# A change to a kernel

A Trainium2 kernel in raw Bass. Each change is traced through the code before it is run; then its result is given, and at the end why.

## The inputs

From the reference program:

~~~python
kernel_name = 'mk_gnn_resnorm_d2_gnn_r16_b51d02'
~~~

The reference program's inputs, by name, type and shape:

~~~text
x: float32 [6250, 32]
src: int32 [106250]
dst: int32 [106250]
edge_attr_3: float32 [106250, 3]
edge_weight: float32 [106250]
edge_weight1: float32 [106250, 1]
L0_gnn_Wl: float32 [3, 32, 256]
L0_gnn_bl: float32 [3, 256]
L0_gnn_Wr: float32 [3, 32, 256]
L0_gnn_br: float32 [3, 256]
L0_gnn_att: float32 [3, 8, 32]
L0_gnn_conv_bias: float32 [3, 32]
L0_gnn_bn_gamma: float32 [3, 32]
L0_gnn_bn_beta: float32 [3, 32]
L1_gnn_w1: float32 [1, 64]
L1_gnn_b1: float32 [64]
L1_gnn_w2: float32 [64, 384]
L1_gnn_b2: float32 [384]
~~~

## The kernel

This version passes the check below. Parts that the changes do not touch are left out, as marked.

~~~python
import itertools
from contextlib import ExitStack
from math import pi, sqrt
import concourse.bass as bass
import numpy as np
from concourse import mybir
P = 128
N, C, H, LAYERS, E = 6250, 32, 8, 3, 106250
BLOCKS = -(-N // P)
NB = 4 * -(-BLOCKS // 4)
PAIR = 2 * P
PAIRS = -(-E // PAIR)
ROWS = PAIRS + 1
S6 = 6
BODIES = 8
GS = S6 * BODIES
NBODIES = 2 * -(-(PAIRS + BLOCKS - 1) // (2 * S6))
GROUPS = -(-NBODIES // BODIES)
LASTB = NBODIES - (GROUPS - 1) * BODIES
NS = NBODIES * S6
NSP = -(-NS // P) * P
KQ = NSP // P
J = 3
CH = 16
CW = J * PAIR
C1 = C + 1
HC = H * C
AGG = H * C1 + H
ZW = HC + H
BIG = 1.0e30
NOWHERE = 8192
NSLOPE = 0.2
EPS = 1e-5
SELF = NB // 2
ZS = SELF + NS
QS = NS // J + SELF
AGGS = NS + GROUPS + 1
NUMBERS = NS + 2
LAG = 3
AHEAD = 8
WIDE = 8 + 8 * 5
ALU = mybir.AluOpType
ACT = mybir.ActivationFunctionType
AX = mybir.AxisListType
F32, BF16, I32 = mybir.dt.float32, mybir.dt.bfloat16, mybir.dt.int32
F32R = mybir.dt.float32r
def steps_of(l, g, i, s):
    return l * NS + (g * BODIES + i) * S6 + s
def pin(engine, count):
    return count if isinstance(count, int) else engine.snap(count)
def gatv2_program(nc, x, src, dst, edge_w, edge_v, Wl, bl, Wr, br, att, conv_bias, gamma, beta,
                  w1, b1, w2, b2, out):
    ctx = ExitStack()
    with ctx:
        def sb(name, shape, dt=F32):
            return ctx.enter_context(nc.sbuf_tensor(name, shape, dt))
        def sem(name):
            return ctx.enter_context(nc.semaphore(name))
        def dram(name, shape, dt=F32):
            return nc.dram_tensor(name, shape, dt, kind="Internal").ap()
        table = dram("table", (P * BLOCKS, 3 * C))
        table1 = dram("table1", (P * BLOCKS, WIDE))
        keys = dram("keys", (1, NSP * PAIR + 2))
        dlocs = dram("dlocs", (1, NSP * PAIR), BF16)
        flags = dram("flags", (P, GROUPS, 3 * CW + 1), BF16)
        w_rows = dram("w_rows", (1, NSP * PAIR))
        v_edges = dram("v_edges", (P, NSP * 2 * 3))
        xn = sb("xn", [P, NB, C])
        hn = sb("hn", [P, NB, C])
        x4 = sb("x4", [P, NB, 2, 2 * C], BF16)
        acc = sb("acc", [P, NB, AGG])
        self_l = sb("self_l", [P, NB, H])
        brow = sb("brow", [1, (NBODIES + 2) * 8], I32)
        srci = sb("srci", [P, NSP, 2], I32)
        ndloc = sb("ndloc", [P, NSP, 2])
        laste = sb("laste", [P, NSP, 2])
# ... lines 77 to 92 left out
        bt = sb("bt", [P, LAYERS, C])
        idx = sb("idx", [P, 2 * S6, 2], I32)
        xg = sb("xg", [P, S6, 2, P + C])
        xs = sb("xs", [P, 2, GS, 2, C1])
        dr = sb("dr", [P, S6, PAIR], BF16)
        oht = sb("oht", [P, S6, PAIR], BF16)
# ... lines 99 to 130 left out
        psum = ctx.enter_context(nc.psum_tensor("psum", [P, 8, 512], F32))
        def z_ps(r, lo=0, hi=ZW):
            return psum[:, 2 * r:2 * r + 2, lo:hi]
        def sums_ps(r):
            return psum[:, 6 + r, 0:9 * C].rearrange("p (g t) -> p g t", t=9)
        def xt_ps(r):
            return psum[:, 4 + r, :]
        def agg_ps(r):
            return psum[:, 6 + r, 0:AGG]
        lt_ps = psum[:, 0:2, :].rearrange("p a b -> p (a b)")[:, 0:CW]
        def tp_ps(j):
            return psum[:, (2, 3, 7)[j], 0:PAIR]
        def carver(flat):
            at = [0]
            def carve(shape, dt=F32, parts=P):
                n = int(np.prod(shape))
                a = flat[0:parts, at[0]:at[0] + (n if dt != BF16 else n // 2)]
                at[0] += n if dt != BF16 else n // 2
                assert at[0] <= flat.shape[1], at
                a = a if dt == F32 else a.bitcast(dt)
                if len(shape) == 1:
                    return a
                names = "abcd"[:len(shape)]
                return a.rearrange(f"p ({' '.join(names)}) -> p {' '.join(names)}", **dict(zip(names, shape)))
            return carve
        in_acc = carver(acc[:].rearrange("p a b -> p (a b)"))
        in_xs = carver(xs[:].rearrange("p a b c d -> p (a b c d)"))
        LANE = ROWS * PAIR // P
        dsti = in_acc([LANE], I32)
# ... lines 160 to 194 left out
        HELD = 96
        feat = xg
        vec = in_l1([NSP, 2, 3])
        unit = in_l1([NS, 2, 5])
        norm = in_l1([2, NS, 2])
        acc1 = in_l1([NB, C])
        wide = xs[:].rearrange("p a b c d -> p (a b c d)")[:, 2560:2560 + NB * WIDE].rearrange("p (b c) -> p b c", b=NB)
        wb = at[0:64].rearrange("p a b -> p (a b)").rearrange("p (s e) -> p s e", s=S6)
        rp = in_l1([C])
# ... lines 204 to 210 left out
        w2e = lg[:].rearrange("p k c h -> p (k c h)")[:, 0:384]
        pb = xs[:].rearrange("p a b c d -> p (a b c d)")[:, 0:S6 * 768].rearrange("p (a e i x) -> p a e i x", a=S6, e=2, i=3)
        w2raw = xs[:].rearrange("p a b c d -> p (a b c d)")[0:65, 2048:2048 + 384]
        w1c = sb("w1c", [64, 2])
# ... lines 215 to 230 left out
        gat = [sem(f"gat{s}") for s in range(S6)]
        drl = [sem(f"drl{h}") for h in range(2)]
        front_done = sem("front_done")
        xt_done = sem("xt_done")
        xs_done = sem("xs_done")
# ... lines 236 to 245 left out
        acc_done = sem("acc_done")
        idx_done = sem("idx_done")
        xw_done = sem("xw_done")
        fl_done = sem("fl_done")
# ... lines 250 to 306 left out
        def blocks_from(engine, t, j, n):
            regs = [engine.alloc_register(f"block{next(names)}") for _ in range(n)]
            engine.load(regs, brow[0:1, t * 8 + j:t * 8 + j + n] if isinstance(t, int) else brow[0:1, bass.ds(t * 8 + j, n)])
            return [engine.snap(r, donate=True, min_val=0, max_val=BLOCKS - 1) for r in regs]
        block = ctx.enter_context(nc.Block())
# ... lines 312 to 314 left out
        WEIGHT_LOADS = 18
        COUNTS, BOUNDS, MASKS, STEPS, SEQUENCES, FIELDS = range(1, 7)
        @block.sync
        def _(sp):
# ... lines 319 to 342 left out
            sp.dma_start(firstb[:], bass.AP(tensor=dlocs.tensor, offset=0,
                                            ap=[[0, H], [GS * PAIR, GROUPS]]),
                         allow_slow_non_contiguous=True).then_inc(s_kw, 16)
            for g in range(GROUPS + 2):
# ... lines 347 to 349 left out
                if g < GROUPS:
                    sp.dma_start(kwins[g % 2], bass.AP(tensor=keys.tensor, offset=g * GS * PAIR,
                                                       ap=[[CW, CH], [0, H], [1, CW + 2]])).then_inc(s_win[g % 2], 16)
            sp.wait_ge(s_ready, 1)
# ... lines 354 to 356 left out
            def load_places(l, g, i):
                for half in range(2):
                    n = steps_of(l, g, i, 3 * half)
                    k0 = (g * BODIES + i) * S6 + 3 * half
                    sp.wait_ge(oht_done, AHEAD + n - 3)
                    sp.dma_start(dr[:, 3 * half:3 * half + 3, :].rearrange("p s e -> p (s e)"),
                                 dlocs[0, bass.ds(k0 * PAIR, 3 * PAIR)].partition_broadcast(P)).then_inc(drl[half], 16)
            with sp.Fori(0, LAYERS) as l:
                sp.wait_ge(hl_new, l + 1)
# ... lines 366 to 377 left out
            sp.wait_ge(acc_done, AHEAD + LAYERS * AGGS + 1)
            sp.dma_start(hn[:, 0:BLOCKS, :], x).then_inc(x0_in, 16)
            sp.dma_start(vec.rearrange("p k e f -> p (k e f)"), v_edges).then_inc(v_in, 16)
            sp.dma_start(w2raw[0:64], w2).then_inc(v_in, 16)
            sp.dma_start(w2raw[64:65], b2.rearrange("(o k) -> o k", o=1)).then_inc(v_in, 16)
            sp.dma_start(w1c[:, 0:1], w1.rearrange("o q -> q o")).then_inc(v_in, 16)
            sp.dma_start(w1c[:, 1:2], b1.rearrange("(q o) -> q o", o=1)).then_inc(v_in, 16)
            sp.wait_ge(x_new, LAYERS + 2)
            sp.dma_start(table1.rearrange("(p b) c -> p b c", p=P), wide[:, 0:BLOCKS, :]).then_inc(tab_new, 16)
            with sp.Fori(0, NS // S6) as i:
                for half in range(2):
                    k0 = i * S6 + 3 * half
                    sp.wait_ge(hid_done, AHEAD + k0 - 3)
                    sp.dma_start(wb[:, 3 * half:3 * half + 3, :].rearrange("p s e -> p (s e)"),
                                 w_rows[0, bass.ds(k0 * PAIR, 3 * PAIR)].partition_broadcast(64)).then_inc(wbl[half], 16)
            sp.wait_ge(x_new, LAYERS + 3)
            sp.dma_start(out, xn[:, 0:BLOCKS, :]).then_inc(s_out, 16)
            sp.wait_ge(s_out, 16)
        @block.gpsimd
        def _(pool):
            io = dict(allow_small_or_imprecise_dtypes=True)
            nc.gpsimd.iota(iota_f[:], pattern=[[1, P]], base=0, channel_multiplier=0, **io).then_inc(s_iota, 1)
            nc.gpsimd.iota(iota_p[:], pattern=[[1, 1]], base=0, channel_multiplier=1, **io).then_inc(s_iota, 1)
            nc.gpsimd.iota(iota_k, pattern=[[1, NSP]], base=0, channel_multiplier=0, **io).then_inc(s_iota, 1)
            nc.gpsimd.iota(kcol, pattern=[[P, KQ]], base=0, channel_multiplier=1, **io).then_inc(s_iota, 1)
            nc.gpsimd.iota(iota_i, pattern=[[1, P]], base=0, channel_multiplier=0).then_inc(s_iota, 1)
            nc.gpsimd.iota(part_i[:, 0:1], pattern=[[1, 1]], base=0, channel_multiplier=1).then_inc(s_iota, 1)
            nc.gpsimd.memset(xg[:], 0.0)
            pool.wait_ge(s_set, STEPS)
            for table_rows, to, done in ((src, srow, s_rows), (dst, drow, s_rows), (edge_w, wrow, s_rows2), (edge_v, vrow, s_rows2)):
                for q in range(KQ):
                    nc.gpsimd.indirect_dma_start(
                        out=to[:, q, :], out_offset=None, in_=table_rows,
                        in_offset=bass.IndirectOffsetOnAxis(ap=tci[:, q:q + 1], axis=0)).then_inc(done, 16)
            def then():
                pool.sem_inc(passed, 1)
            def number(k, s):
                nc.gpsimd.tensor_copy(idx[:, s, :], srci[:, bass.ds(k, 1), :].rearrange("p o t -> p (o t)")).then_inc(idx_done, 1)
            rowsets = xs[:].rearrange("p g s q c -> p (g s) q c")
            def keep_rows(t, to, s):
                pool.wait_ge(gat[s], 32 * t + 32)
                then()
                nc.gpsimd.tensor_copy(to, xg[:, s, :, P:P + C]).then_inc(xs_done, 1)
            def attention_body(l, i, starts):
                k0 = i * 2 * S6
                for s in range(2 * S6):
                    pool.wait_ge(front_done, AHEAD + l * ZS + k0 + s + 1 - S6)
                    pool.wait_ge(xs_done, AHEAD + l * NS + k0 + s + 1 - S6)
                    pool.wait_ge(idx_done, AHEAD + l * NUMBERS + k0 + s + 1)
                    for t in range(2):
                        then()
                        nc.gpsimd.indirect_dma_start(
                            out=xg[:, s % S6, t, 2 * C:5 * C], out_offset=None, in_=table,
                            in_offset=bass.IndirectOffsetOnAxis(ap=idx[:, s, t:t + 1], axis=0)).then_inc(gat[s % S6], 16)
                        if t == 0 and (s >= LAG or not starts):
                            to = rowsets[:, bass.ds((k0 + (2 * GS + s - LAG)) % (2 * GS), 1), :, 0:C].rearrange("p o q c -> p (o q) c") \
                                if not starts else rowsets[:, s - LAG, :, 0:C]
                            keep_rows(l * NBODIES + i * 2 + (s - LAG) // S6, to, (s - LAG) % S6)
                    number(k0 + s + 2, (s + 2) % (2 * S6))
            def self_rows(l, m, block, r):
                pool.wait_ge(gb_done, AHEAD + l * SELF + m - 1)
                two = bass.ds(block, 2) if not isinstance(block, int) else slice(block, block + 2)
                nc.gpsimd.tensor_tensor(
                    xp[:, r].rearrange("p b (h c) -> p b h c", h=H),
                    xn[:, two, :].unsqueeze(2).to_broadcast([P, 2, H, C]),
                    gate[:, 3, two, :].unsqueeze(3).to_broadcast([P, 2, H, C]),
                    ALU.mult).then_inc(xp_done, 1)
            pool.sem_inc(xs_done, AHEAD)
            pool.sem_inc(idx_done, AHEAD)
            pool.sem_inc(xp_done, AHEAD)
            pool.wait_ge(s_seq, 96)
            pool.wait_ge(s_ready, 1)
            nc.gpsimd.memset(acc[:], 0.0).then_inc(acc_done, 1)
            with pool.Fori(0, LAYERS) as l:
                pool.wait_ge(x_new, l + 1)
                then()
                for s in range(2):
                    number(s, s)
                pool.wait_ge(tab_new, 48 * (l + 1))
                then()
                attention_body(l, 0, True)
                with pool.Fori(1, NBODIES // 2) as i:
                    attention_body(l, i, False)
                for s in range(S6 - LAG, S6):
                    keep_rows((l + 1) * NBODIES - 1, rowsets[:, (NS - S6 + s) % (2 * GS), :, 0:C], s)
                pool.wait_ge(f_g, l + 1)
                then()
                for r in range(2):
                    self_rows(l, r, 2 * r, r)
                with pool.Fori(1, SELF // 2) as i:
                    for r in range(2):
                        self_rows(l, i * 2 + r, i * 4 + 2 * r, r)
                pool.wait_ge(gb_done, AHEAD + (l + 1) * SELF)
                then()
                nc.gpsimd.memset(acc[:], 0.0).then_inc(acc_done, 1)
            def gather1(k, s):
                pool.wait_ge(pa_done, HELD + k + 1 - S6)
                pool.wait_ge(pb_done, HELD + k + 1 - S6)
                then()
                for e in range(2):
                    nc.gpsimd.indirect_dma_start(
                        out=feat[:, s, e, 8:8 + WIDE], out_offset=None, in_=table1,
                        in_offset=bass.IndirectOffsetOnAxis(ap=idx[:, s, e:e + 1], axis=0)).then_inc(gat[s], 16)
            def numbers1(k, half):
                nc.gpsimd.tensor_copy(idx[:, 3 * half:3 * half + 3, :], srci[:, bass.ds(k, 3), :]).then_inc(idx_done, 1)
            def cross(i, half, batch):
                for s in range(3 * half, 3 * half + 3):
                    pool.wait_ge(gat[s], 32 * LAYERS * NBODIES + 32 * i + 32)
                f5 = feat[:, 3 * half:3 * half + 3].rearrange("p s e f -> p (s e) f")[:, :, 16:56].rearrange("p n (i v) -> p n i v", i=5)
                unit5 = unit[:, bass.ds(i * S6 + 3 * half, 3)].rearrange("p s e i -> p (s e) i")
                r5 = lambda a: unit5[:, :, a:a + 3].unsqueeze(3).to_broadcast([P, 6, 3, 8])
                t1, t2 = (tq[:, k].rearrange("p n (i v) -> p n i v", i=3) for k in (1, 2))
                pool.wait_ge(q_done, HELD + batch)
                then()
                nc.gpsimd.tensor_tensor(t1, f5[:, :, 2:5], r5(1), ALU.mult).then_inc(t_done, 1)
                nc.gpsimd.tensor_tensor(t2, f5[:, :, 1:4], r5(2), ALU.mult).then_inc(t_done, 1)
                pool.wait_ge(t_done, HELD + 2 * batch + 2)
                pool.wait_ge(pb_done, HELD + i * S6 + 3 * half - 3)
                then()
                nc.gpsimd.tensor_tensor(gq[:, half, :, :, 8:16], t1, t2, ALU.subtract).then_inc(q_done, 1)
            def gathers1(i, half, batch, before):
                k = i * S6 + 3 * half
                pool.wait_ge(idx_done, AHEAD + LAYERS * NUMBERS + batch + 1)
                gather1(k, 3 * half)
                if before is not None:
                    cross(*before)
                for s in range(1, 3):
                    gather1(k + s, 3 * half + s)
            pool.wait_ge(tab_new, 48 * LAYERS + 16)
            pool.wait_ge(l1_go, 1)
            numbers1(0, 0)
            gathers1(0, 0, 0, None)
            numbers1(3, 1)
            with pool.Fori(0, NBODIES - 1) as i:
                gathers1(i, 1, 2 * i + 1, (i, 0, 2 * i))
                numbers1(i * S6 + S6, 0)
                gathers1(i + 1, 0, 2 * i + 2, (i, 1, 2 * i + 1))
                numbers1(i * S6 + S6 + 3, 1)
            gathers1(NBODIES - 1, 1, 2 * NBODIES - 1, (NBODIES - 1, 0, 2 * NBODIES - 2))
            cross(NBODIES - 1, 1, 2 * NBODIES - 1)
        @block.tensor
        def _(pe):
# ... lines 520 to 530 left out
            for r in range(2 * KQ):
                q, e = r // 2, slice((r % 2) * P, (r % 2) * P + P)
                if r >= 2:
                    pe.wait_ge(s_trc, r - 1)
                for f, rows in enumerate((srcf, dl, lastr)):
                    pe.transpose(psum[:, 4 + 2 * (r % 2), f * P:f * P + P], rows[:, q, e], ident[:])
                for f in range(3):
                    last = pe.transpose(psum[:, 5 + 2 * (r % 2), f * P:f * P + P],
                                        vrow.rearrange("p q (e f) -> p q e f", f=3)[:, q, e, f], ident[:])
                last.then_inc(s_tr, 1)
            pe.sem_inc(front_done, AHEAD)
            pe.sem_inc(z_done, AHEAD)
            pe.sem_inc(agg_done, AHEAD)
            pe.sem_inc(gt_done, AHEAD)
            pe.sem_inc(o_done, AHEAD)
            def front(zk, mk, s, gathered, b):
                r = s % 2
                pe.wait_ge(gat[s], gathered + 32)
                pe.wait_ge(xt_done, AHEAD + zk - 1)
                for e in range(2):
                    pe.transpose(xt_ps(r)[:, e * P:(e + 1) * P], xg[:, s, e, 0:P], ident[:])
                if isinstance(b, tuple):
                    b = blocks_from(pe, b[0], b[1], 1)[0]
                pe.wait_ge(oht_done, AHEAD + mk + 1)
                for part in range(2):
                    last = pe.matmul(xt_ps(r)[0:2 * C, 0:PAIR], x4[:, bass.ds(b, 1), part, :].rearrange("p o c -> p (o c)"),
                                     oht[:, s, :], start=(part == 0), stop=(part == 1))
                last.then_inc(front_done, 1)
            def zed(l, zn, r):
                pe.wait_ge(xt_done, AHEAD + zn + 1)
                pe.wait_ge(lin_done, AHEAD + zn - 1)
                for e in range(2):
                    out_z = z_ps(r)[:, e, :]
                    rows = xt[:, r, e * P:(e + 1) * P].bitcast(F32R)
                    pe.matmul(out_z, rows, wz_hi[:, bass.ds(l, 1), :].rearrange("p o z -> p (o z)").bitcast(F32R),
                              start=True, stop=False)
                    pe.matmul(out_z, rows, wz_lo[:, bass.ds(l, 1), :].rearrange("p o z -> p (o z)").bitcast(F32R),
                              start=False, stop=False)
                    last = pe.matmul(out_z, ones_b[:], bz[:, bass.ds(l, 1), :].rearrange("p o z -> p (o z)"),
                                     start=False, stop=True)
                last.then_inc(z_done, 1)
            def aggregate(m, added, s):
                r = s % 2
                pe.wait_ge(relu_done, AHEAD + m + 1)
                pe.wait_ge(pm_done, AHEAD + m + 1)
                pe.wait_ge(px_done, AHEAD + m + 1)
                pe.wait_ge(acc_done, AHEAD + added + 1)
                for e in range(2):
                    last = pe.matmul(agg_ps(r), oh[:, s % 3, e, :], px[:, s % 3, e, :], start=(e == 0), stop=(e == 1))
                last.then_inc(agg_done, 1)
            def pe_body(l, g, i, a, b, ends_group):
                k0 = (g * BODIES + i) * S6
                gathered = pin(pe, (l * NBODIES + g * BODIES + i) * 32)
                z0 = pin(pe, l * ZS + k0)
                m0 = pin(pe, l * NS + k0)
                added = pin(pe, l * AGGS + g - 1 + k0 - GS)
                fronts = min(S6, S6 - 4 if ends_group else S6) if a else 0
                at_blocks = blocks_from(pe, g * BODIES + i + 1, 0, fronts) if fronts else None
                for s in range(S6):
                    if s < fronts:
                        front(z0 + (s + 4), m0 + (s + 4), (s + 4) % S6, gathered + 32 * ((s + 4) // S6), at_blocks[s])
                    if b:
                        aggregate(m0 + (s - GS), added + s, s)
                    if a and (s + 2 < S6 or not ends_group):
                        zed(l, z0 + (s + 2), s % 2)
            def pe_group(l, g, a, b, n=BODIES):
                with pe.Fori(0, n - 1) as i:
                    pe_body(l, g, i, a, b, False)
                pe_body(l, g, n - 1, a, b, True)
            def early_fronts(l, g, steps):
                for s in steps:
                    front(l * ZS + g * GS + s, l * NS + g * GS + s, s, (l * NBODIES + g * BODIES) * 32, (g * BODIES, 2 + s))
            def pe_maxima(l, g, more):
                q = l * GROUPS + g
                pe.wait_ge(r_done, AHEAD + l * ZS + ((g + 1) * GS if more else NS))
                for k in range(2 * J):
                    last = pe.transpose(lt_ps[:, k * P:(k + 1) * P], lg[:, k].rearrange("p c h -> p (c h)"), ident[:])
# ... lines 608 to 626 left out
                if more:
                    zed(l, l * ZS + (g + 1) * GS, 0)
                    early_fronts(l, g + 1, (3,))
                    pe.wait_ge(c_mg, (q + 1) * J)
                    zed(l, l * ZS + (g + 1) * GS + 1, 1)
            def self_front(l, m, r):
                pe.wait_ge(xw_done, AHEAD + l * SELF + m + 1)
                pe.wait_ge(xt_done, AHEAD + l * ZS + NS + m - 1)
                for e in range(2):
                    last = pe.transpose(xt_ps(r)[:, e * P:(e + 1) * P], xw[:, r, e, :], ident[:])
                last.then_inc(front_done, 1)
            def transposed_sums(l, m, r):
                pe.wait_ge(gb_done, AHEAD + l * SELF + m + 1)
                pe.wait_ge(at_done, AHEAD + l * SELF + m - 1)
                for e in range(2):
                    for j in range(2):
                        last = pe.transpose(psum[:, 2 * r, e * HC + j * P:e * HC + (j + 1) * P], gb[:, r, e, j * P:(j + 1) * P], ident[:])
                last.then_inc(gt_done, 1)
            def layer_output(l, m, r):
                pe.wait_ge(at_done, AHEAD + l * SELF + m + 1)
                pe.wait_ge(h_done, AHEAD + l * SELF + m - 1)
                for e in range(2):
                    for j in range(2):
                        last = pe.matmul(psum[:, 4 + r, e * C:(e + 1) * C], at[:, r, e * HC + j * P:e * HC + (j + 1) * P],
                                         wn[:, bass.ds(l, 1), j, :].rearrange("p o c -> p (o c)"),
                                         start=(j == 0), stop=(j == 1))
                last.then_inc(o_done, 1)
            with pe.Fori(0, LAYERS) as l:
                pe.wait_ge(x4_new, l + 1)
                early_fronts(l, 0, (0, 1, 2, 3))
                for s in range(2):
                    zed(l, l * ZS + s, s)
                pe_group(l, 0, True, False)
                with pe.Fori(1, GROUPS - 1) as g:
                    pe_maxima(l, g - 1, True)
# ... lines 662 to 664 left out
                for i in range(LASTB, BODIES):
                    pe_body(l, GROUPS - 1, i, False, True, True)
                pe_maxima(l, GROUPS - 1, False)
                pe_group(l, GROUPS, False, True, LASTB)
                for r in range(2):
                    self_front(l, r, r)
                with pe.Fori(0, SELF // 2 - 1) as i:
                    for r in range(2):
                        zed(l, l * ZS + NS + i * 2 + r, r)
                    for r in range(2):
                        self_front(l, i * 2 + 2 + r, r)
                for r in range(2):
                    zed(l, l * ZS + NS + SELF - 2 + r, r)
                transposed_sums(l, 0, 0)
                with pe.Fori(0, SELF // 2 - 1) as i:
# ... lines 680 to 691 left out
            def radial(k, r):
                pe.wait_ge(hid_done, AHEAD + k + 1)
                pe.wait_ge(pa_done, HELD + k - 1)
                pe.wait_ge(pb_done, HELD + k - 1)
                for e in range(2):
                    rows = hid[:, r, e * P:(e + 1) * P]
                    last = pe.matmul(psum[:, 2 * r + e, 0:HC + P], rows, w2e[:], start=True, stop=True)
                last.then_inc(rr_done, 1)
            def sum_messages(k, s, batch):
                r = s % 2
                pe.wait_ge(oh1_done, AHEAD + k + 1)
                pe.wait_ge(msg_done, HELD + batch + 1)
                pe.wait_ge(pb_done, HELD + k + 1)
                pe.wait_ge(ad_done, HELD + k - 1)
                parts = sums_ps(r)
                for e in range(2):
                    prod = pb[:, s, e].rearrange("p i (u t) -> p (i u) t", t=16)
                    for h in range(2):
                        pe.matmul(parts[:, 0:24, 0:8], oh[:, r, e, :], prod[:, :, 8 * h:8 * h + 8],
                                  start=(e == 0 and h == 0), stop=(e == 1 and h == 1))
                for e in range(2):
                    last = pe.matmul(parts[:, :, 8], oh[:, r, e, :], msg[:, s // 3, 2 * (s % 3) + e, 0:C], start=(e == 0), stop=(e == 1))
                last.then_inc(ag1_done, 1)
            radial(0, 0)
            for s in range(3):
                radial(s + 1, (s + 1) % 2)
            with pe.Fori(0, NS // S6 - 1) as i:
                for s in range(3):
                    radial(i * S6 + 3 + s + 1, s % 2)
                    sum_messages(i * S6 + s, s, 2 * i)
                for s in range(3):
                    radial(i * S6 + 6 + s + 1, (s + 1) % 2)
                    sum_messages(i * S6 + 3 + s, 3 + s, 2 * i + 1)
            for s in range(3):
                if s < 2:
                    radial(NS - 3 + s + 1, s % 2)
                sum_messages(NS - S6 + s, s, NS // 3 - 2)
            for s in range(3):
                sum_messages(NS - 3 + s, 3 + s, NS // 3 - 1)
        @block.scalar
        def _(act):
            op = nc.scalar
            act.sem_inc(xt_done, AHEAD)
            act.sem_inc(lin_done, AHEAD)
            act.sem_inc(pm_done, AHEAD)
            act.sem_inc(abs_done, AHEAD)
            act.sem_inc(relu_done, AHEAD)
            act.sem_inc(xw_done, AHEAD)
            act.sem_inc(at_done, AHEAD)
            act.wait_ge(s_ready, 2)
            def one_hot(m, k, r):
                act.wait_ge(agg_done, AHEAD + m - 2)
                act.wait_ge(relu_done, AHEAD + m)
                for e in range(2):
                    last = op.activation(dist[:, e, :], iota_f[:], ACT.Abs,
                                         bias=ndloc[:, bass.ds(k, 1), e])
                last.then_inc(abs_done, 1)
                act.wait_ge(abs_done, AHEAD + m + 1)
                op.activation(oh[:, r], dist[:], ACT.Relu, bias=1.0, scale=-1.0).then_inc(relu_done, 1)
            def keep(zk, s):
                r = s % 2
                act.wait_ge(front_done, AHEAD + zk + 1)
                act.wait_ge(z_done, AHEAD + zk - 1)
                op.copy(xt[:, r, :].bitcast(F32R), xt_ps(r)[:, 0:PAIR]).then_inc(xt_done, 1)
            def linear(zn, r):
                act.wait_ge(u_done, AHEAD + zn + 1)
                op.copy(u[:, r, :, :, C], z_ps(r, HC, ZW)).then_inc(lin_done, 1)
            def weights_of(m, k, i, s):
                c, j = i * 2 + s // J, s % J
                one_hot(m, k, s % 3)
                op.copy(px[:, s % 3, :, H * C1:AGG],
                        mg[:, 2 * j:2 * j + 2, bass.ds(c, 1), :].rearrange("p e o h -> p e (o h)")).then_inc(pm_done, 1)
            def act_body(l, g, i, a, b, ends_group, ends_b=None):
                k0 = pin(act, (g * BODIES + i) * S6)
                z0 = pin(act, l * ZS + k0)
                m0 = pin(act, l * NS + k0 - GS)
                for s in range(S6):
                    if a:
                        linear(z0 + s, s % 2)
                    if b and (s + 1 < S6 or not (ends_group if ends_b is None else ends_b)):
                        weights_of(m0 + (s + 1), k0 + (s + 1 - GS), i, s + 1)
                    if a and (s + 3 < S6 or not ends_group):
                        keep(z0 + (s + 3), s + 3)
            def act_group(l, g, a, b, n=BODIES, more_b=0):
                if a:
                    keep(l * ZS + g * GS + 2, 2)
                if b:
                    weights_of(l * NS + (g - 1) * GS, (g - 1) * GS, 0, 0)
                with act.Fori(0, n - 1) as i:
                    act_body(l, g, i, a, b, False)
                act_body(l, g, n - 1, a, b, True, more_b == 0)
                for i in range(n, n + more_b):
                    act_body(l, g, i, False, b, False, i == n + more_b - 1)
            def act_maxima(l, g, more):
                q = l * GROUPS + g
                if more:
                    keep(l * ZS + (g + 1) * GS, 0)
                    keep(l * ZS + (g + 1) * GS + 1, 1)
                act.wait_ge(c_fx, q + 1)
                op.activation(fix[:, 2:3], fix[:, 1:2], ACT.Exp).then_inc(c_fe, 1)
                for j in range(J):
                    act.wait_ge(c_sub, q * J + j + 1)
                    op.activation(pg[:, 2 * j:2 * j + 2], lg[:, 2 * j:2 * j + 2], ACT.Exp).then_inc(c_pg, 1)
                act.wait_ge(c_mg, (q + 1) * J)
            def self_rows(l, m, r):
                act.wait_ge(front_done, AHEAD + l * ZS + NS + m - 1)
                pair = bass.ds(m * 2, 2) if not isinstance(m, int) else slice(m * 2, m * 2 + 2)
                twice = xw[:, r].rearrange("p e (q t c) -> p t e q c", q=2, t=2)
                op.copy(twice[:, 0], hn[:, pair, :].unsqueeze(2).to_broadcast([P, 2, 2, C]))
                op.copy(twice[:, 1], x_lo[:, pair, :].unsqueeze(2).to_broadcast([P, 2, 2, C])).then_inc(xw_done, 1)
            def self_keep(l, m, r):
                act.wait_ge(front_done, AHEAD + l * ZS + NS + m + 1)
                act.wait_ge(z_done, AHEAD + l * ZS + NS + m - 1)
                op.copy(xt[:, r, :].bitcast(F32R), xt_ps(r)[:, 0:PAIR]).then_inc(xt_done, 1)
            with act.Fori(0, LAYERS) as l:
                act.wait_ge(x_new, l + 1)
                keep(l * ZS, 0)
                keep(l * ZS + 1, 1)
                act_group(l, 0, True, False)
                with act.Fori(1, GROUPS - 1) as g:
                    act_maxima(l, g - 1, True)
                    act_group(l, g, True, True)
                act_maxima(l, GROUPS - 2, True)
                act_group(l, GROUPS - 1, True, True, LASTB, BODIES - LASTB)
                act_maxima(l, GROUPS - 1, False)
                act_group(l, GROUPS, False, True, LASTB)
                for r in range(2):
                    self_rows(l, r, r)
                with act.Fori(0, SELF // 2 - 1) as i:
                    for r in range(2):
                        self_keep(l, i * 2 + r, r)
                    for r in range(2):
                        self_rows(l, i * 2 + 2 + r, r)
                    for r in range(2):
                        linear(l * ZS + NS + i * 2 + r, r)
                for r in range(2):
                    self_keep(l, SELF - 2 + r, r)
                for r in range(2):
                    linear(l * ZS + NS + SELF - 2 + r, r)
                act.wait_ge(f_exp, l + 1)
                op.activation(gate[:, 0:2], gate[:, 0:2], ACT.Exp).then_inc(f_gate, 1)
                with act.Fori(0, SELF // 2) as i:
                    for r in range(2):
                        m = l * SELF + i * 2 + r
                        act.wait_ge(gt_done, AHEAD + m + 1)
                        act.wait_ge(o_done, AHEAD + m - 1)
                        op.copy(at[:, r, 0:2 * HC], psum[:, 2 * r, 0:2 * HC]).then_inc(at_done, 1)
                act.wait_ge(n_var, l + 1)
                op.activation(hsum[:, 2, :], hsum[:, 2, :], ACT.Sqrt).then_inc(n_sqrt, 1)
            for counter in (hid_done, oh1_done, abs1_done, fq_done):
                act.sem_inc(counter, AHEAD)
            act.wait_ge(ln_var, 1)
            op.activation(stat[:, 1, :], stat[:, 1, :], ACT.Sqrt).then_inc(ln_sqrt, 1)
            act.wait_ge(ln_var, 2)
            op.activation(norm[:, 0], norm[:, 0], ACT.Sqrt).then_inc(ln_sqrt, 1)
            act.wait_ge(l1_go, 1)
            def hidden(k, s, t):
                act.wait_ge(wbl[s // 3], 16 * t + 16)
                act.wait_ge(rr_done, AHEAD + k - 1)
                op.activation(hid[0:64, s % 2, :], wb[:, s, :], ACT.Relu, bias=w1c[:, 1:2], scale=w1c[:, 0:1]).then_inc(hid_done, 1)
            def one_hot1(k, r):
                act.wait_ge(ag1_done, AHEAD + k - 1)
                act.wait_ge(oh1_done, AHEAD + k)
                for e in range(2):
                    last = op.activation(dist[:, e, :], iota_f[:], ACT.Abs, bias=ndloc[:, bass.ds(k, 1), e])
                last.then_inc(abs1_done, 1)
                act.wait_ge(abs1_done, AHEAD + k + 1)
                op.activation(oh[:, r], dist[:], ACT.Relu, bias=1.0, scale=-1.0).then_inc(oh1_done, 1)
            def vectors(i, half, batch):
                for s in range(3 * half, 3 * half + 3):
                    act.wait_ge(gat[s], 32 * LAYERS * NBODIES + 32 * i + 32)
                act.wait_ge(pb_done, HELD + i * S6 + 3 * half - 3)
                op.copy(gq[:, half, :, :, 0:8], feat[:, 3 * half:3 * half + 3, :, 16:40].rearrange("p s e (i v) -> p (s e) i v", i=3)).then_inc(fq_done, 1)
            def act_step(i, s, batch, starts, ends):
                k = i * S6 + s
                if not ends or s + 2 < S6:
                    hidden(k + 2, (s + 2) % S6, i + (s + 2) // S6)
                if not starts or s >= 2:
                    one_hot1(k - 2, s % 2)
                if s % 3 == 1 and (not ends or s < 3):
                    vectors(i + (s + 2) // S6, (s // 3 + 1) % 2, batch + 1)
            hidden(0, 0, 0)
            hidden(1, 1, 0)
            vectors(0, 0, 0)
            for s in range(S6):
                act_step(0, s, s // 3, True, False)
            with act.Fori(1, NS // S6 - 1) as i:
                for s in range(S6):
                    act_step(i, s, 2 * i + s // 3, False, False)
            for s in range(S6):
                act_step(NS // S6 - 1, s, NS // 3 - 2 + s // 3, False, True)
            for k in (NS - 2, NS - 1):
                one_hot1(k, k % 2)
# ... lines 885 to 887 left out
        def _(v):
            op = nc.vector
            def seq(instruction):
                v.drain()
                return instruction
# ... lines 893 to 949 left out
            op.tensor_copy(by_body[:, 0, 2:S6], psum[0:1, 3, 0:S6 - 2])
            op.tensor_copy(by_body[:, 1:NBODIES + 1, 0:S6], psum[0:1, 3, S6 - 2:S6 - 2 + NS].rearrange("o (t j) -> o t j", j=S6))
            op.tensor_scalar(bcol, steps[:, :, 0], float(P), None, ALU.mult)
            seq(op.tensor_tensor(tcol, kcol, steps[:, :, 1], ALU.add))
# ... lines 954 to 1041 left out
            def one_hot_t(loaded, zk, s):
                v.wait_ge(drl[s // 3 % 2], loaded + 16 * (s // S6) + 16)
                v.wait_ge(front_done, AHEAD + zk + 1 - S6)
                op.tensor_scalar(oht[:, s % S6, :], dr[:, s % S6, :], iota_p[:, 0:1], None, ALU.is_equal).then_inc(oht_done, 1)
            def weighted(l, zn, r):
                v.wait_ge(z_done, AHEAD + zn + 1)
                v.wait_ge(r_done, AHEAD + zn - 1)
                op.scalar_tensor_tensor(
                    u[:, r, :, :, 0:C], z_ps(r, 0, HC).rearrange("p e (h c) -> p e h c", h=H), 0.0,
                    atts[:, bass.ds(l, 1), :].rearrange("p o (h c) -> p o h c", h=H).to_broadcast([P, 2, H, C]),
                    ALU.max, ALU.mult).then_inc(u_done, 1)
            def over_channels(zn, r, to):
                v.wait_ge(u_done, AHEAD + zn + 1)
                v.wait_ge(lin_done, AHEAD + zn + 1)
                op.tensor_reduce(to, u[:, r], AX.X, ALU.add).then_inc(r_done, 1)
            def logits_at(c, j):
                return lg[:, 2 * j:2 * j + 2, bass.ds(c, 1) if not isinstance(c, int) else slice(c, c + 1), :].rearrange("p e o h -> p e (o h)")
            def weigh_rows(m, ring, i, s):
                r, c, j = s % 3, i * 2 + s // J, s % J
                v.wait_ge(xs_done, AHEAD + m + 1)
                v.wait_ge(agg_done, AHEAD + m - 2)
                rows = xs[:].rearrange("p g s q c -> p (g s) q c")[:, bass.ds(ring + s, 1), :, :].rearrange("p o e c -> p (o e) c")
                op.tensor_tensor(
                    px[:, r, :, 0:H * C1].rearrange("p e (h c) -> p e h c", h=H),
                    rows.unsqueeze(2).to_broadcast([P, 2, H, C1]),
                    pg[:, 2 * j:2 * j + 2, bass.ds(c, 1), :].rearrange("p e o h -> p e (o h)").unsqueeze(3).to_broadcast([P, 2, H, C1]),
                    ALU.mult).then_inc(px_done, 1)
            def add_sums(m, added, r, b):
                v.wait_ge(agg_done, AHEAD + m + 1)
                v.wait_ge(acc_done, AHEAD + added + 2)
                sums = acc[:, bass.ds(b, 1), :].rearrange("p o a -> p (o a)")
                op.tensor_tensor(sums, sums, agg_ps(r), ALU.add).then_inc(acc_done, 1)
# ... lines 1074 to 1107 left out
            def early_places(l, g, steps):
                for s in steps:
                    one_hot_t((l * NBODIES + g * BODIES) * 16, l * ZS + g * GS + s, s)
            open_f, open_b = fl[:, CW + 1:2 * CW + 1], fl[:, 2 * CW + 1:3 * CW + 1]
            def running(l, g):
                q = l * GROUPS + g
                v.wait_ge(fl_done, 16 * q + 16)
                op.tensor_scalar(ends[:, 2, :], mask_c[:], open_f[:, CW - 1:CW], None, ALU.mult)
                op.tensor_scalar(ends[:, 3, :], mask_c[:], open_b[:, 0:1], None, ALU.mult)
                v.wait_ge(c_lt, q + 1)
                op.tensor_tensor_scan(run_f, fl[:, 0:CW], lt_ps, -BIG, ALU.add, ALU.max)
                op.tensor_tensor_scan(run_b[:, ::-1], fl[:, 1:CW + 1][:, ::-1], lt_ps[:, ::-1], -BIG, ALU.add, ALU.max)
            def maxima(l, g, more):
# ... lines 1121 to 1167 left out
                seq(op.tensor_scalar(fixn[:], psum[:, 6, 0:H], 1.0, None, ALU.add))
                v.wait_ge(acc_done, AHEAD + l * AGGS + 1 + g * (GS + 1))
                sums = acc[:, bass.ds(b, 1), 0:H * C1].rearrange("p o (h c) -> p (o h) c", h=H)
                op.tensor_tensor(sums, sums, fixn[:].unsqueeze(2).to_broadcast([P, H, C1]), ALU.mult).then_inc(acc_done, 1)
# ... lines 1172 to 1176 left out
            def blocks(m):
                return bass.ds(m * 2, 2) if not isinstance(m, int) else slice(m * 2, m * 2 + 2)
            def normalized(l, m, r):
                out_g = gb[:, r].rearrange("p b (h c) -> p b h c", h=H)
                v.wait_ge(gt_done, AHEAD + l * SELF + m - 1)
                seq(op.tensor_tensor(out_g, acc[:, blocks(m), 0:H * C1].rearrange("p b (h c) -> p b h c", h=H)[:, :, :, 0:C],
                                     gate[:, 2, blocks(m), :].unsqueeze(3).to_broadcast([P, 2, H, C]), ALU.mult))
                v.wait_ge(xp_done, AHEAD + l * SELF + m + 1)
                op.tensor_tensor(out_g, out_g, xp[:, r].rearrange("p b (h c) -> p b h c", h=H), ALU.add).then_inc(gb_done, 1)
            def residuals(l, i):
                v.wait_ge(o_done, AHEAD + l * SELF + i * 2 + 2)
                here = hn[:, bass.ds(i * 4, 4), :] if not isinstance(i, int) else hn[:, i * 4:i * 4 + 4, :]
                rows = xn[:, bass.ds(i * 4, 4), :] if not isinstance(i, int) else xn[:, i * 4:i * 4 + 4, :]
                seq(op.scalar_tensor_tensor(here.rearrange("p (r b) c -> p r (b c)", r=2), psum[:, 4:6, 0:2 * C], 1.0 / H,
                                            cb2[:, bass.ds(l, 1), :].to_broadcast([P, 2, 2 * C]), ALU.mult, ALU.add))
                seq(op.scalar_tensor_tensor(here, here, slope[:, bass.ds(l, 1)], here, ALU.mult, ALU.max))
                op.tensor_tensor(here, here, rows, ALU.add).then_inc(h_done, 2)
            with v.Fori(0, LAYERS) as l:
                v.sem_inc(x_new, 1)
# ... lines 1196 to 1221 left out
                v.wait_ge(acc_done, AHEAD + (l + 1) * AGGS)
                v.wait_ge(r_done, AHEAD + (l + 1) * ZS)
                sums = acc[:, :, 0:H * C1].rearrange("p b (h c) -> p b h c", h=H)
                den, top = sums[:, :, :, C], acc[:, :, H * C1:AGG]
# ... lines 1226 to 1327 left out
            def prepare(i, half, batch):
                for s in range(3 * half, 3 * half + 3):
                    v.wait_ge(gat[s], 32 * LAYERS * NBODIES + 32 * i + 32)
                f5 = feat[:, 3 * half:3 * half + 3].rearrange("p s e f -> p (s e) f")[:, :, 16:56].rearrange("p n (i v) -> p n i v", i=5)
                unit5 = unit[:, bass.ds(i * S6 + 3 * half, 3)].rearrange("p s e i -> p (s e) i")
                v.wait_ge(dt_done, HELD + batch)
                op.tensor_tensor(tq[:, 0].rearrange("p n (i v) -> p n i v", i=3), f5[:, :, 0:3],
                                 unit5[:, :, 0:3].unsqueeze(3).to_broadcast([P, 6, 3, 8]), ALU.mult).then_inc(dm_done, 1)
            def scalar_product(i, half, batch):
                v.wait_ge(pa_done, HELD + i * S6 + 3 * half - 3)
                v.wait_ge(dm_done, HELD + batch + 1)
                op.tensor_reduce(feat[:, 3 * half:3 * half + 3].rearrange("p s e f -> p (s e) f")[:, :, 0:8],
                                 tq[:, 0].rearrange("p n (i v) -> p n v i", i=3), AX.X, ALU.add).then_inc(dt_done, 1)
            def block_of(k):
                t, j = k
                return blocks_from(v, t, 2 + j if j < S6 - 2 else j - (S6 - 2) + 8, 1)[0]
# ... lines 1344 to 1371 left out
            def messages(k, half, batch):
                v.wait_ge(pr_done, HELD + k + 3)
                op.tensor_tensor(msg[:, half, :, 0:24].rearrange("p n (i u) -> p n i u", u=8),
                                 msg[:, half, :, 32:40].unsqueeze(2).to_broadcast([P, 6, 3, 8]),
                                 unit[:, bass.ds(k, 3)].rearrange("p s e i -> p (s e) i")[:, :, 0:3].unsqueeze(3).to_broadcast([P, 6, 3, 8]),
                                 ALU.mult).then_inc(msg_done, 1)
            def sum_inputs(k, s):
                v.wait_ge(ag1_done, AHEAD + k + 1)
                v.wait_ge(ad_done, HELD + k)
                op.tensor_reduce(rp, sums_ps(s % 2), AX.X, ALU.add).then_inc(rp_done, 1)
            def add_messages(k, b):
                v.wait_ge(rp_done, HELD + k + 1)
                sums = acc1[:, bass.ds(b, 1), :].rearrange("p o c -> p (o c)")
                op.tensor_tensor(sums, sums, rp, ALU.add).then_inc(ad_done, 1)
            def two_batches(i, starts):
                k = i * S6
                for s in range(3):
                    products(k + 3 + s, 3 + s, 2 * i + 1, k + s, None if starts and s == 0 else k + s - 1,
                             (i + 1, 0, 2 * i + 2) if s == 2 else None, (i, s - 1) if s else (i - 1, S6 - 1))
                messages(k + 3, 1, 2 * i + 1)
                for s in range(3):
                    products(k + 6 + s, s, 2 * i + 2, k + 3 + s, k + 2 + s,
                             (i + 1, 1, 2 * i + 3) if s == 2 else None, (i, 2 + s))
                messages(k + 6, 0, 2 * i + 2)
# ... lines 1396 to 1416 left out
_INS = ['x', 'src', 'dst', 'edge_weight', 'edge_attr_3', 'L0_gnn_Wl', 'L0_gnn_bl', 'L0_gnn_Wr', 'L0_gnn_br',
        'L0_gnn_att', 'L0_gnn_conv_bias', 'L0_gnn_bn_gamma', 'L0_gnn_bn_beta',
        'L1_gnn_w1', 'L1_gnn_b1', 'L1_gnn_w2', 'L1_gnn_b2']
def kernel(**inputs):
# ... lines 1421 to 1424 left out
    for name in _INS:
# ... lines 1426 to 1434 left out
        args.append(nc.dram_tensor(name, a.shape, mybir.dt.from_np(a.dtype), kind="ExternalInput").ap())
    args.append(nc.dram_tensor("out", (P, BLOCKS, C), F32, kind="ExternalOutput").ap())
# ... lines 1437 to 1441 left out
~~~

## The check

Each version is built for the chip and then run in the instruction-level simulator with its race detector on. The run must end, and the outputs must be finite and agree with the reference within bounds. A version can fail by a data race, a semaphore race, a deadlock, NaN or inf, wrong values, a read of memory that it has not written, or a refusal by the build. The simulator fills memory that was never written with NaN and refuses most reads of bytes that still belong to an earlier tile. The race detector takes semaphore waits and drains, with what follows from them, as order. Queue order serves between TensorE's matmuls and transposes, except in the row-tile case below; on another engine it does not order a compute instruction's write after an earlier compute instruction's read, whatever the distance. It also counts as data races, when nothing orders them, two engines on one PSUM bank and 32-partition quadrant, reads included; two matmuls from different row tiles of one tiling mode into one bank and quadrant; and two Pool instructions in which different Q7 cores both read or both write the same 16 partitions, the cores being counted from each operand's start partition. A wait on an engine's compute instruction covers its earlier compute instructions. Most reads of SBUF or PSUM bytes last written under another tensor's name are refused, padding included.

## Change 1, to the kernel above

~~~diff
--- before.py
+++ after.py
@@ -35,8 +35,7 @@
 ZS = SELF + NS
 QS = NS // J + SELF
 AGGS = NS + GROUPS + 1
-NUMBERS = NS + 2
-LAG = 3
+NUMBERS = NBODIES + 1
 AHEAD = 8
 WIDE = 8 + 8 * 5
 ALU = mybir.AluOpType
@@ -411,29 +410,26 @@
                         in_offset=bass.IndirectOffsetOnAxis(ap=tci[:, q:q + 1], axis=0)).then_inc(done, 16)
             def then():
                 pool.sem_inc(passed, 1)
-            def number(k, s):
-                nc.gpsimd.tensor_copy(idx[:, s, :], srci[:, bass.ds(k, 1), :].rearrange("p o t -> p (o t)")).then_inc(idx_done, 1)
-            rowsets = xs[:].rearrange("p g s q c -> p (g s) q c")
-            def keep_rows(t, to, s):
-                pool.wait_ge(gat[s], 32 * t + 32)
-                then()
-                nc.gpsimd.tensor_copy(to, xg[:, s, :, P:P + C]).then_inc(xs_done, 1)
-            def attention_body(l, i, starts):
+            def numbers(k, half):
+                rows = srci[:, bass.ds(k, S6), :] if not isinstance(k, int) else srci[:, k:k + S6, :]
+                nc.gpsimd.tensor_copy(idx[:, half * S6:half * S6 + S6, :], rows).then_inc(idx_done, 1)
+            def attention_body(l, i):
                 k0 = i * 2 * S6
+                z0 = pin(pool, l * ZS + k0)
+                m0 = pin(pool, l * NS + k0)
+                copied = pin(pool, l * NUMBERS + i * 2)
                 for s in range(2 * S6):
-                    pool.wait_ge(front_done, AHEAD + l * ZS + k0 + s + 1 - S6)
-                    pool.wait_ge(xs_done, AHEAD + l * NS + k0 + s + 1 - S6)
-                    pool.wait_ge(idx_done, AHEAD + l * NUMBERS + k0 + s + 1)
+                    pool.wait_ge(front_done, AHEAD + z0 + s + 1 - S6)
+                    pool.wait_ge(xs_done, AHEAD + m0 + s + 1 - S6)
+                    if s % S6 == 0:
+                        pool.wait_ge(idx_done, AHEAD + copied + s // S6 + 1)
                     for t in range(2):
                         then()
                         nc.gpsimd.indirect_dma_start(
                             out=xg[:, s % S6, t, 2 * C:5 * C], out_offset=None, in_=table,
                             in_offset=bass.IndirectOffsetOnAxis(ap=idx[:, s, t:t + 1], axis=0)).then_inc(gat[s % S6], 16)
-                        if t == 0 and (s >= LAG or not starts):
-                            to = rowsets[:, bass.ds((k0 + (2 * GS + s - LAG)) % (2 * GS), 1), :, 0:C].rearrange("p o q c -> p (o q) c") \
-                                if not starts else rowsets[:, s - LAG, :, 0:C]
-                            keep_rows(l * NBODIES + i * 2 + (s - LAG) // S6, to, (s - LAG) % S6)
-                    number(k0 + s + 2, (s + 2) % (2 * S6))
+                    if s % S6 == S6 - 1:
+                        numbers(k0 + s + 1, 1 - s // S6)
             def self_rows(l, m, block, r):
                 pool.wait_ge(gb_done, AHEAD + l * SELF + m - 1)
                 two = bass.ds(block, 2) if not isinstance(block, int) else slice(block, block + 2)
@@ -442,7 +438,6 @@
                     xn[:, two, :].unsqueeze(2).to_broadcast([P, 2, H, C]),
                     gate[:, 3, two, :].unsqueeze(3).to_broadcast([P, 2, H, C]),
                     ALU.mult).then_inc(xp_done, 1)
-            pool.sem_inc(xs_done, AHEAD)
             pool.sem_inc(idx_done, AHEAD)
             pool.sem_inc(xp_done, AHEAD)
             pool.wait_ge(s_seq, 96)
@@ -451,15 +446,12 @@
             with pool.Fori(0, LAYERS) as l:
                 pool.wait_ge(x_new, l + 1)
                 then()
-                for s in range(2):
-                    number(s, s)
+                numbers(0, 0)
                 pool.wait_ge(tab_new, 48 * (l + 1))
                 then()
-                attention_body(l, 0, True)
+                attention_body(l, 0)
                 with pool.Fori(1, NBODIES // 2) as i:
-                    attention_body(l, i, False)
-                for s in range(S6 - LAG, S6):
-                    keep_rows((l + 1) * NBODIES - 1, rowsets[:, (NS - S6 + s) % (2 * GS), :, 0:C], s)
+                    attention_body(l, i)
                 pool.wait_ge(f_g, l + 1)
                 then()
                 for r in range(2):
@@ -733,6 +725,7 @@
             op = nc.scalar
             act.sem_inc(xt_done, AHEAD)
             act.sem_inc(lin_done, AHEAD)
+            act.sem_inc(xs_done, AHEAD)
             act.sem_inc(pm_done, AHEAD)
             act.sem_inc(abs_done, AHEAD)
             act.sem_inc(relu_done, AHEAD)
@@ -753,6 +746,9 @@
                 act.wait_ge(front_done, AHEAD + zk + 1)
                 act.wait_ge(z_done, AHEAD + zk - 1)
                 op.copy(xt[:, r, :].bitcast(F32R), xt_ps(r)[:, 0:PAIR]).then_inc(xt_done, 1)
+            def keep_rows(ring, s):
+                op.copy(xs[:].rearrange("p g s q c -> p (g s) q c")[:, bass.ds(ring, 1) if not isinstance(ring, int) else slice(ring, ring + 1), :, 0:C].rearrange("p o q c -> p (o q) c"),
+                        xg[:, s % S6, :, P:P + C]).then_inc(xs_done, 1)
             def linear(zn, r):
                 act.wait_ge(u_done, AHEAD + zn + 1)
                 op.copy(u[:, r, :, :, C], z_ps(r, HC, ZW)).then_inc(lin_done, 1)
@@ -765,6 +761,7 @@
                 k0 = pin(act, (g * BODIES + i) * S6)
                 z0 = pin(act, l * ZS + k0)
                 m0 = pin(act, l * NS + k0 - GS)
+                ring = pin(act, g % 2 * GS + i * S6) if a else None
                 for s in range(S6):
                     if a:
                         linear(z0 + s, s % 2)
@@ -772,9 +769,11 @@
                         weights_of(m0 + (s + 1), k0 + (s + 1 - GS), i, s + 1)
                     if a and (s + 3 < S6 or not ends_group):
                         keep(z0 + (s + 3), s + 3)
+                        keep_rows(ring + (s + 3), s + 3)
             def act_group(l, g, a, b, n=BODIES, more_b=0):
                 if a:
                     keep(l * ZS + g * GS + 2, 2)
+                    keep_rows(g % 2 * GS + 2, 2)
                 if b:
                     weights_of(l * NS + (g - 1) * GS, (g - 1) * GS, 0, 0)
                 with act.Fori(0, n - 1) as i:
@@ -785,8 +784,9 @@
             def act_maxima(l, g, more):
                 q = l * GROUPS + g
                 if more:
-                    keep(l * ZS + (g + 1) * GS, 0)
-                    keep(l * ZS + (g + 1) * GS + 1, 1)
+                    for s in range(2):
+                        keep(l * ZS + (g + 1) * GS + s, s)
+                        keep_rows((g + 1) % 2 * GS + s, s)
                 act.wait_ge(c_fx, q + 1)
                 op.activation(fix[:, 2:3], fix[:, 1:2], ACT.Exp).then_inc(c_fe, 1)
                 for j in range(J):
@@ -805,8 +805,9 @@
                 op.copy(xt[:, r, :].bitcast(F32R), xt_ps(r)[:, 0:PAIR]).then_inc(xt_done, 1)
             with act.Fori(0, LAYERS) as l:
                 act.wait_ge(x_new, l + 1)
-                keep(l * ZS, 0)
-                keep(l * ZS + 1, 1)
+                for s in range(2):
+                    keep(l * ZS + s, s)
+                    keep_rows(s, s)
                 act_group(l, 0, True, False)
                 with act.Fori(1, GROUPS - 1) as g:
                     act_maxima(l, g - 1, True)
~~~

### Trace

1. Hunks in order.
- Constants: `NUMBERS` goes from `NS + 2` to `NBODIES + 1`, and `LAG` goes.
- Pool: `number`, `rowsets` and `keep_rows` go. `numbers(k, half)` copies six steps of `srci` into half of `idx`. `attention_body` pins `z0`, `m0`, `copied`, and waits on `idx_done` only at s = 0 and 6.
- Pool: the initial `xs_done` increment goes.
- Pool: the layer loop begins with one `numbers(0, 0)`, and the tail of `keep_rows` goes.
- ACT: it gains `act.sem_inc(xs_done, AHEAD)` and a `keep_rows(ring, s)` copying `xg[:, s % S6, :, P:P + C]` into `xs`, with a pinned `ring`. Calls follow `keep` in `act_body`, `act_group`, `act_maxima` and the layer head.

2. Sizes. PAIRS = ceil(106250/256) = 416 and BLOCKS = 49. NBODIES = 2·ceil(464/12) = 78, GROUPS = 10, LASTB = 6, NS = 468, NSP = 512, GS = 48. The new `NUMBERS` is 79. Pool issues one `numbers(0, 0)` and two per body over 39 bodies, which is 79.

3. Does each `idx_done` wait name the right copy? Body i at s = 0 waits for `AHEAD + 79l + 2i + 1`. Earlier copies this layer number 1 + 2i, so its own half-0 copy is included. At s = 6 it waits for 2i + 2, and the copy issued at s = 5 is number 2i + 2. In the middle body i = 20, the values are 41 and 42. Layer 1 waits for `AHEAD + LAYERS * NUMBERS + batch + 1`, which is 237 copies plus its own, consistent with the total.

4. Could `numbers` overwrite indices that a gather still reads? At s = 5 it writes half 1, last used by steps k0-6 to k0-1. Before that, `pool.wait_ge(front_done, AHEAD + z0 + s + 1 - S6)` with s = 5 asks for `AHEAD + z0`, so every front through k0-1 is done. Each front began with `pe.wait_ge(gat[s], gathered + 32)`, so both gathers of each step had landed. At s = 11 the wait is for z0 + 6, covering steps 0 to 5 of the body, which are the readers of half 0. Both cases fit exactly, with nothing to spare and nothing missing.

5. Between layers, the last call is `numbers(468, 0)`, followed in the next layer by `numbers(0, 0)` on the same bytes. Between them Pool does `self_rows` with `xp_done`, DVE waits on `xp_done` before `gb_done`, and Pool waits on `gb_done`. That chain covers the older copy. `numbers1(0, 0)` lies behind the same chain.

6. The last call reads `srci[:, 468:474]`, within 512 columns. Were 470 to 473 written? The PE setup loop transposes 2·KQ = 8 full P-wide slices of `srcf`, giving all 128 steps for each of four q. The copy into `srci` is left out, but 468 and 469 were already read and lie in the same q = 3 slice. The values gathered there are replaced before use. The copy's form, three-dimensional with a run-time start, matches `numbers1`.

7. ACT's copy has no wait on `gat`, while the removed Pool copy had one. Is the read of `xg` ordered after the gather? Every `keep_rows` follows a `keep` of the same step, which contains `act.wait_ge(front_done, AHEAD + zk + 1)`. PE's front of that step starts after `gat[s]` reaches its full 32, and `front_done` comes from its last matmul. The order is DMA, `gat`, PE, `front_done`, ACT. The Trainium skill's DMA page says the full increment means the data has landed, so the dropped wait is replaced transitively.

8. Reuse of `xg`: the gather of step k waits for `front_done` and `xs_done` through k-6. The latter now counts ACT copies. Their order in a group is 0, 1 (head or `act_maxima`), 2 (`act_group`), then s + 3 = 3..8 per body, with the last body giving only its 3, 4, 5. A group of eight has 2 + 1 + 7·6 + 3 = 48; the last has 2 + 1 + 5·6 + 3 = 36. The sum is 9·48 + 36 = 468 = NS, in step order, so `AHEAD + m + 1` in `weigh_rows` keeps its meaning. The initial 8 now comes from ACT, the sole remaining incrementer.

9. Slots. Before, step k used k mod 96. Now it is `g % 2 * GS + i*S6 + s`, equal because GS = 48. Step 8 of body i is step 2 of the next body, and `ring + 8` lands there. The largest ring index outside an int body is 48 + 0..., bounded by 47 within the group; group 9 ends at 48 + 35 = 83. All are below 96. With i an int, `pin` returns an int when g is also an int, and the slice branch takes it; otherwise `bass.ds` is used. The source and destination are both [P, 2, 32] fp32 in SBUF, legal for ACT, and column C is untouched.

10. Can ACT overwrite an `xs` row that DVE still reads? A write in group g replaces group g-2's row, read by `weigh_rows` during group g-1. In ACT's own stream the last `weights_of` of that pass has `act.wait_ge(agg_done, AHEAD + m - 2)`, so aggregates through step 44 of the 48 are done, and PE's aggregate waits for `px_done`, incremented by `weigh_rows`. Rows 0 to 44 are therefore released before `act_maxima` starts. Rows 45 to 47 are written in the late bodies, after further `agg_done` waits and `u_done` waits on DVE. At a layer boundary `act.wait_ge(x_new, l + 1)` follows all of DVE's previous layer. Setup use of `xs` is also behind `x_new`.

11. A cycle? Gather k needs ACT's copy k-6. PE's front k already needs `xt_done` through `keep(k-2)`, which on ACT's in-order queue follows `keep_rows(k-3)`. The new dependence is weaker than one already there. Across a group end, early fronts 0 to 3 need copies from the finished group. No loop forms.

12. Layer-1 reuse: `wide`, `pb` and `w2raw` sit in `xs`, now last written by ACT. DVE waited for `xs_done` before weighing, and the `acc_done` and `gb_done` chain leads on to SP. `feat` gathers write columns 8 to 55 of `xg`, clear of ACT's 128 to 159.

13. Build side: ACT gains one pinned value per body and Pool three, against PE's four plus block registers. The `%` on a loop value appeared on Pool already. `dve_body` and `dve_group` are left out, but step 10 rests on printed waits. No printed line still uses `LAG` or `number`.

14. Weighing: no fault was met. The riskiest access is ACT's read of `xg` without its own `gat` wait, closed by `act.wait_ge(front_done, AHEAD + zk + 1)` through PE's `gat` wait; next is the `idx` overwrite, closed exactly at s = 5 and s = 11. The forecast is that the version passes, with residual doubt over unprinted uses of the altered names and register limits.

Verdict before the run: it passes the check (chance of passing: 88 in 100).

### Result

The version passed the check. It also gave the right result on a Trainium2 chip.

## Why change 1 passed

A near version failed with a data race:

~~~text
RaceCondition: Single-core race (core 0)
WRITE(idx) without proper synchronization with prior op READ(idx) that updates gat4 to 16, but this WRITE only waited on gat4 >= 0.
Prior Instruction I-415 :  PL DMACopy out=[dt.float32@xg_set+1344:[[1920, 128], [1, 96]]] in=[dt.float32@table_set:[[96, 6272], [1, 96]], dt.int32@idx_set+8:[[24, 128], [1, 1]], R[Pool_last_index_413]] queue=qPoolDynamic mode=Copy oob_is_err=True cce_op=AluOpType.bypass single_packet=False ant_dge_precooked=False  update:S[gat4]+=16
Current Instruction I-479 :  PL TensorCopy out=[dt.int32@idx_set:[[24, 128], [1, 12]]] in=[dt.int32@srci_set+24:[[1024, 128], [1, 12]]]  update:S[idx_done]++1
~~~

From that version to this one:

~~~diff
--- before.py
+++ after.py
@@ -429,6 +429,6 @@
                             out=xg[:, s % S6, t, 2 * C:5 * C], out_offset=None, in_=table,
                             in_offset=bass.IndirectOffsetOnAxis(ap=idx[:, s, t:t + 1], axis=0)).then_inc(gat[s % S6], 16)
-                    if s % S6 == 2:
-                        numbers(k0 + s // S6 * S6 + S6, 1 - s // S6)
+                    if s % S6 == S6 - 1:
+                        numbers(k0 + s + 1, 1 - s // S6)
             def self_rows(l, m, block, r):
                 pool.wait_ge(gb_done, AHEAD + l * SELF + m - 1)
~~~

The easiest place to break was the reuse of `idx`: `numbers` overwrites six steps' indices that earlier gathers may still be reading. It is now called at `if s % S6 == S6 - 1:`, after that step's `pool.wait_ge(front_done, AHEAD + z0 + s + 1 - S6)`. At s = 11 that asks for z0 + 6, so fronts 0 to 5 of the body are done. Each began after `pe.wait_ge(gat[s], gathered + 32)`, so all gathers reading half 0 had finished. At s = 5 it asks for z0, which frees half 1.

The near version called `numbers` at `s % S6 == 2`. At s = 8 the wait asks only for z0 + 3, which covers steps 0 to 2, while `numbers(k0 + 12, 0)` writes slots 0 to 5. The message names that pair: I-479 writes 12 elements from `idx` offset 0, reading `srci_set+24` (k = 12). I-415 reads `idx_set+8`, slot 4, first gather, and brings gat4 to 16. No wait orders them ("only waited on gat4 >= 0").

The deciding rule, a compute instruction's write needs a wait or an explicit drain covering the earlier reads, comes from the check and the message; the counts come from the code. The near version on a chip: not run.

The trace in hindsight. The forecast was right. Step 4 decided it, with z0 at s = 5 and z0 + 6 at s = 11, the counts that the near version lacks. Step 7 soundly closes the moved `xg` read.

Step 9, "The largest ring index outside an int body is 48 + 0...": this is not a finished count. The loop bodies of an odd full group reach 48 + 6·6 + 8 = 92, and its last body, with the offset of 47 that the step names, reaches 48 + 47 = 95; the conclusion, below 96, stands. Step 6, "The values gathered there": columns 468 to 473 are only copied into `idx`; no printed gather uses them before `numbers(0, 0)` or `numbers1` replaces them.

Steps 6 and 10 lean partly on left-out lines, the copy into `srci` and `dve_body`. The pass settles step 14's doubts about unprinted names and registers.

To carry over. When per-step index copies are merged into one batch copy, check that the semaphore wait in force at the point of issue covers the last gather reading any slot of the batch, not just the first slots.
